# A change to a kernel

A Trainium2 kernel in raw Bass. Each change is traced through the code before it is run; then its result is given, and at the end why.

## The inputs

The reference program's inputs, by name, type and shape:

~~~text
L0_attn_x: float32 [8, 512, 128]
L0_attn_W_in: float32 [128, 1056]
L0_attn_A_log: float32 [32]
L0_attn_dt_bias: float32 [32]
L0_attn_B_norm_bias: float32 [1, 64]
L0_attn_C_norm_bias: float32 [1, 64]
L0_attn_W_out: float32 [256, 128]
L0_ffn_W_r: float32 [128, 128]
L0_ffn_W_k: float32 [128, 128]
L0_ffn_W_v: float32 [128, 128]
L0_ffn_mu_r: float32 [128]
L0_ffn_mu_k: float32 [128]
~~~

## The kernel

This version passes the check below. Parts that the changes do not touch are left out, as marked.

~~~python
from contextlib import ExitStack
import numpy as np
import concourse.bass as bass
from concourse import mybir
F32 = mybir.dt.float32
I32 = mybir.dt.int32
ALU = mybir.AluOpType
ACT = mybir.ActivationFunctionType
AX_X = mybir.AxisListType.X
B, T, D = 8, 512, 128
L = 64
NC_ = T // L
NQ = B // 2
NT = NC_ * NQ
H, P, R, N = 32, 8, 2, 64
DI = H * P
G3 = R + 1
O_BC, O_Z, O_X, O_S = 0, G3 * N, G3 * N + DI, G3 * N + DI + DI * R
NS = 3 * H
WCOLS = O_S + NS
AK = 8
MAX_A = 68.0 / (0.5 * L / 2)
EPS_LN, EPS_RMS = 1e-5, 1e-6
SCALE2_INV = float(N * R)
MAGIC = 1.5 * 2.0 ** 23
TWO_PI_HI = 6.28125
TWO_PI_LO = float(2 * np.pi - 6.28125)
PI_IN = 3.1415925
MOM = 6
FLAG_AT = 6
LA_AT, B_AT, PRE_AT, EG_AT, ANG_AT = 5, 8, 17, 20, 28
F_AT, TABLES_AT = 10, 15
P_B, P_CUM, P_F, P_S = 2, 4, 6, 8
FAC_POW = MOM + 3
CONSTS = ["ident", "strict", "tri", "ones", "centre", "late", "early", "shift", "edge", "hot"]
# ... lines 36 to 52 left out
    return np.concatenate([mats[n] for n in CONSTS], axis=1).astype(np.float32)
def build(nc, x, w_in, a_log, dt_bias, bc_bias, w_out, w_r, w_k, w_v, mu, consts, out, force_general=False):
    ctx = ExitStack()
    with ctx:
        def sb(name, *shape, dt=F32):
            return ctx.enter_context(nc.sbuf_tensor(name, list(shape), dt))
        def sem(name):
            return ctx.enter_context(nc.semaphore(name))
        def at(buf, i):
            if isinstance(i, int):
                return buf[:, i, :]
            return buf[:, bass.ds(i, 1), :].rearrange("p a n -> p (a n)")
        def wait_past(eng, semaphore, value):
            if not isinstance(value, int) or value > 0:
                eng.wait_ge(semaphore, value)
        def steps(eng, n, body, first=1):
            for k in range(first):
                body(k)
            with eng.Fori(first, n) as k:
                body(k)
        x_all = sb("x_all", 128, NT, D)
        xnT_all = sb("xnT_all", 128, NT, 128)
        o_all = sb("o_all", 128, NT, D)
        w_sb = sb("w_sb", 128, WCOLS)
        cm = sb("cm", 128, len(CONSTS), 128)
# ... lines 78 to 83 left out
        dtb_sb = sb("dtb_sb", 128, H)
        negA = sb("negA", 128, H)
# ... lines 86 to 88 left out
        small = sb("small", 128, NT, NS)
        dt_all = sb("dt_all", 128, NT, H)
        g_all = sb("g_all", 128, NT, H)
        b_all = sb("b_all", 128, NT, H)
        la_all = sb("la_all", 128, NT, H)
        ec_all = sb("ec_all", 128, NT, H)
        eg_all = sb("eg_all", 128, NT, H)
        f_all = sb("f_all", 128, NT, H)
        cs_all = sb("cs_all", 128, NT, 4 * H)
# ... lines 98 to 101 left out
        halfn = sb("halfn", 128, 8)
        epst = sb("epst", 128, 4)
        one = sb("one", 128, 1)
        bank = [ctx.enter_context(nc.psum_tensor(f"bank{n}", [128, 512], F32)) for n in range(8)]
        def c_(name):
            return cm[:, CONSTS.index(name), :]
        s_x = [sem(f"x_loaded{k}") for k in range(4)]
        s_w = sem("w_in_loaded")
        s_w2 = sem("other_weights_loaded")
        s_a = sem("decay_inputs_loaded")
        s_c = sem("consts_loaded")
        s_ones = sem("fills_done")
        prep = sem("prep_vector")
        bn8 = sb("bn8", 128, AK, 6)
        mo8 = sb("mo8", 128, 6, AK)
        rs8 = sb("rs8", 128, AK)
        xn8 = sb("xn8", 128, AK, D)
        xt8 = sb("xt8", 128, AK, 128)
        a_st, a_mo, a_rs, a_xn, a_tr, a_ev, a_mm, a_sm = (sem(n) for n in (
            "a_stats", "a_moments", "a_rstd", "a_normed", "a_transposed", "a_evacuated", "a_projected", "a_small"))
        v2, s2, p2 = sem("tables_vector"), sem("tables_scalar"), sem("tables_tensor")
        mean8 = sem("a_means")
        halfpi = sb("halfpi", 128, 1)
        mdt = sb("mdt", 128, NT)
        def scratch(n):
            return o_all[:].rearrange("p t d -> p (t d)")[:, n * NT * H:(n + 1) * NT * H]\
                .rearrange("p (t h) -> p t h", h=H)
        pre3 = scratch(0)
        turns = scratch(1)
        ang = scratch(2)
        ang_in = scratch(3)
        def flat(buf):
            return buf[:].rearrange("p t h -> p (t h)")
        xt = sb("xt", 128, 2, 128)
# ... lines 136 to 169 left out
        S = {n: sem(n) for n in names}
        G = {n: sem("g_" + n) for n in ("oh x1k fk_ps fk_sb s1 y_ps yk p_ps st zero done".split())}
# ... lines 172 to 190 left out
        C = {n: sem("c_" + n) for n in cnames}
# ... lines 192 to 194 left out
        def chunks(eng, body):
            for k in range(2):
                body(k, k % 2)
            with eng.Fori(1, NC_ // 2 - 1) as cc:
                for par in range(2):
                    body(cc * 2 + par, par)
            for k in range(NC_ - 2, NC_ + 2):
                body(k, k % 2)
# ... lines 203 to 208 left out
        def moments(dve, stats, mo, n, chain, base, eps):
            n = n if isinstance(n, slice) else slice(0, n)
            even, odd = stats[:, n, 1], stats[:, n, 4]
            nc.vector.tensor_tensor(mo[:, 0, n], even, odd, ALU.add).then_inc(chain, 1)
            nc.vector.tensor_tensor(mo[:, 1, n], even, odd, ALU.subtract).then_inc(chain, 1)
            nc.vector.tensor_tensor(mo[:, 2, n], stats[:, n, 2], stats[:, n, 5], ALU.add).then_inc(chain, 1)
            dve.wait_ge(chain, base + 2)
            nc.vector.tensor_tensor(mo[:, 3, n], mo[:, 1, n], mo[:, 1, n], ALU.mult).then_inc(chain, 1)
            dve.wait_ge(chain, base + 4)
            nc.vector.scalar_tensor_tensor(out=mo[:, 4, n], in0=mo[:, 3, n], scalar=float(D // 4),
                                           in1=mo[:, 2, n], op0=ALU.mult, op1=ALU.add).then_inc(chain, 1)
            dve.wait_ge(chain, base + 5)
            nc.vector.tensor_scalar(mo[:, 5, n], mo[:, 4, n], 1.0 / D, float(eps), ALU.mult, ALU.add).then_inc(chain, 1)
        block = ctx.enter_context(nc.Block())
        @block.sync
        def _(sp_):
            for k in range(NC_ // 2):
                for h in range(2):
                    for q in range(0, NQ, 1):
                        (sp_ if q % 2 else sp_).dma_start(
                            x_all[64 * h:64 * h + 64, 8 * k + q:8 * k + q + 5:4, :],
                            x[2 * q + h, 2 * k * L:2 * (k + 1) * L, :].rearrange("(c l) d -> l c d", l=L),
                        ).then_inc(s_x[k], 16)
            with sp_.Fori(0, NC_) as c:
                sp_.wait_ge(C["outv"], (c + 1) * NQ)
                for h in range(2):
                    sp_.dma_start(
                        out.rearrange("(q h) (c l) d -> h c l q d", h=2, l=L)[h, bass.ds(c, 1)]
                        .rearrange("a l q d -> (a l) q d"),
                        o_all[64 * h:64 * h + 64, bass.ds(c * NQ, NQ)]).then_inc(stored, 16)
            sp_.wait_ge(stored, 2 * 16 * NC_)
        @block.gpsimd
        def _(pool):
            for dst, src in ((wo_sb[:], w_out.rearrange("(k p) n -> p k n", p=128)), (wr_sb[:], w_r), (wk_sb[:], w_k),
                             (wv_sb[:], w_v), (mu_sb[:], mu), (bcb_sb[:], bc_bias.partition_broadcast(128))):
                pool.dma_start(dst, src).then_inc(s_w2, 16)
            nc.gpsimd.memset(halfn[:], -0.5).then_inc(s_ones, 1)
            nc.gpsimd.memset(epst[:], EPS_RMS).then_inc(s_ones, 1)
            nc.gpsimd.memset(one[:], 1.0).then_inc(s_ones, 1)
            nc.gpsimd.memset(st[:], 0.0).then_inc(S["st_zero"], 1)
            nc.gpsimd.memset(dup[:], 0.0).then_inc(S["st_zero"], 1)
            nc.gpsimd.memset(curT[:, 1], 0.0).then_inc(S["st_zero"], 1)
            pool.wait_ge(s_ones, 3)
            with pool.Fori(0, NT // AK) as k:
                pool.wait_ge(a_mo, (k + 1) * MOM)
                nc.gpsimd.tensor_tensor(rs8[:], mo8[:, 5, :], halfn[:, 0:AK], ALU.pow).then_inc(a_rs, 1)
            def early(n, par):
                pool.wait_ge(S["bc_ready"], n + 1)
                pool.wait_ge(S["cb_ready"], n)
                nc.gpsimd.tensor_tensor(prod[:], bc[:, par, 0:R * N].rearrange("p (r n) -> p r n", r=R),
                                        bc[:, par, R * N:].unsqueeze(1).broadcast_to([128, R, N]),
                                        ALU.mult).then_inc(S["prod_ready"], 1)
                pool.wait_ge(S["sq_done"], n + 1)
                nc.gpsimd.tensor_tensor(mse[:], msb[:, par], epst[:, 0:R], ALU.add).then_inc(S["mse_ready"], 1)
                pool.wait_ge(S["mse_ready"], n + 1)
                nc.gpsimd.tensor_tensor(rb[:, par], mse[:], halfn[:, 0:R], ALU.pow).then_inc(S["rb_ready"], 1)
                pool.wait_ge(S["rb_ready"], n + 1)
                if not isinstance(n, int) or n >= 2:
                    pool.wait_ge(S["x1_ready"], n - 1)
                nc.gpsimd.tensor_tensor(wx[:, par], at(eg_all, n).unsqueeze(2).broadcast_to([128, H, R]),
                                        rb[:, par].unsqueeze(1).broadcast_to([128, H, R]),
                                        ALU.mult).then_inc(S["w_ready"], 1)
                pool.wait_ge(S["cb_ready"], n + 1)
                if not isinstance(n, int) or n >= 2:
                    pool.wait_ge(S["d1_ready"], n - 1)
                nc.gpsimd.tensor_tensor(cbr[:, par], cb[:], rb[:, par], ALU.mult).then_inc(S["cbr_ready"], 1)
                pool.wait_ge(S["d1_ready"], n + 1)
                if not isinstance(n, int) or n >= 2:
                    pool.wait_ge(S["ys_ready"], n - 1)
                nc.gpsimd.tensor_tensor(dg[:, par].rearrange("p (h e) -> p h e", e=P),
                                        d1[:].rearrange("p (h e) -> p h e", e=P),
                                        at(g_all, n).unsqueeze(2).broadcast_to([128, H, P]),
                                        ALU.mult).then_inc(S["dg_ready"], 1)
# ... lines 282 to 322 left out
            def chunk(k, par):
# ... lines 324 to 328 left out
                nc.gpsimd.tensor_tensor(frs[:, n], fmo[:, 5, n], halfn[:, n], ALU.pow).then_inc(C["pow"], 1)
                if has(k):
                    wait_past(pool, C["r_ps"], k)
                    nc.gpsimd.tensor_tensor(prevT[:, :, 0:1], curT[:, 1 - par, :, L - 1:L],
                                            one[:].unsqueeze(1).broadcast_to([128, B, 1]), ALU.mult).then_inc(C["carried"], 1)
                if isinstance(k, int) and k < 2:
                    for c in range(3 * k + 2, 3 * k + 5):
# ... lines 336 to 338 left out
        def _(act):
            act.dma_start(negA[:], a_log.partition_broadcast(128)).then_inc(s_a, 16)
            act.dma_start(dtb_sb[:], dt_bias.partition_broadcast(128)).then_inc(s_a, 16)
            act.dma_start(cm[:], consts.rearrange("p (n m) -> p n m", m=128)).then_inc(s_c, 16)
            act.dma_start(w_sb[:, O_S:], w_in[:, O_S:]).then_inc(s_w, 16)
            act.dma_start(w_sb[:, 0:O_S], w_in[:, 0:O_S]).then_inc(s_w, 16)
            act.wait_ge(s_a, 32)
            nc.scalar.activation(negA[:], negA[:], ACT.Exp).then_inc(s2, 1)
            def first_phase(k):
                for j in range(2):
                    act.wait_ge(a_tr, k * 2 + j + 1)
                    wait_past(act, a_mm, k * 2 + j)
                    nc.scalar.activation(xt8[:, 4 * j:4 * j + 4], bank[j][:], ACT.Copy).then_inc(a_ev, 1)
                for j in range(2):
                    act.wait_ge(a_ev, k * 2 + j + 1)
                    nc.scalar.activation(xnT_all[:, bass.ds(k * AK + 4 * j, 4)], xt8[:, 4 * j:4 * j + 4],
                                         ACT.Copy).then_inc(a_sm, 1)
                    act.wait_ge(a_mm, k * 2 + j + 1)
                    nc.scalar.activation(small[:, bass.ds(k * AK + 4 * j, 4)],
                                         bank[2 + j][:, 0:4 * NS].rearrange("p (t s) -> p t s", t=4),
                                         ACT.Copy).then_inc(a_sm, 1)
            steps(act, NT // AK, first_phase)
            act.wait_ge(v2, 1)
            nc.scalar.activation(dt_all[:], dt_all[:], ACT.Exp).then_inc(s2, 1)
            act.wait_ge(a_sm, 4 * NT // AK)
            nc.scalar.activation(b_all[:], small[:, :, H:2 * H], ACT.Tanh, scale=0.5).then_inc(s2, 1)
            act.wait_ge(v2, 2)
            nc.scalar.activation(dt_all[:], dt_all[:], ACT.Ln).then_inc(s2, 1)
            act.wait_ge(prep, FLAG_AT)
            for j in range(2):
                act.wait_ge(p2, P_CUM)
                nc.scalar.activation(ec_all[:, 16 * j:16 * j + 16].rearrange("p t h -> p (t h)"), bank[j][:],
                                     ACT.Exp, scale=flag[:, 0:1]).then_inc(s2, 1)
                nc.scalar.activation(eg_all[:, 16 * j:16 * j + 16].rearrange("p t h -> p (t h)"), bank[j][:],
                                     ACT.Exp, scale=flag[:, 1:2]).then_inc(s2, 1)
            for j in range(2):
                act.wait_ge(p2, P_F)
                nc.scalar.activation(f_all[:, 16 * j:16 * j + 16].rearrange("p t h -> p (t h)"), bank[2 + j][:],
                                     ACT.Exp).then_inc(s2, 1)
            nc.scalar.activation(b_all[:], la_all[:], ACT.Exp).then_inc(s2, 1)
            act.wait_ge(v2, ANG_AT)
            for slot, src, scale, bias in ((0, turns, -1.0, halfpi[:, 0:1]), (3, turns, -1.0, halfpi[:, 0:1]),
                                           (2, ang_in, 1.0, 0.0), (1, ang_in, -1.0, 0.0)):
                nc.scalar.activation(cs_all[:, :, slot * H:slot * H + H], src[:], ACT.Sin, scale=scale,
                                     bias=bias).then_inc(s2, 1)
            def copy_in(n, par):
                if not isinstance(n, int) or n >= 2:
                    act.wait_ge(S["x_ps"], n - 1)
                nc.scalar.activation(xt[:, par], at(xnT_all, n), ACT.Copy).then_inc(S["xt_copied"], 1)
            def squares(n, par):
                act.wait_ge(S["bc_ready"], n + 1)
                if not isinstance(n, int) or n >= 2:
                    act.wait_ge(S["rb_ready"], n - 1)
                act.wait_ge(S["sq_done"], n)
                for r in range(R):
                    nc.scalar.activation(junk[:, r * N:r * N + N], bank[0][:, r * N:r * N + N], ACT.Square,
                                         scale=float(N) ** -0.5, accum_out=msb[:, par, r:r + 1])
                nc.scalar.activation(junk[:, R * N:], bank[0][:, R * N:G3 * N], ACT.Square, scale=float(N) ** -0.5,
                                     accum_out=at(csq_all, n)).then_inc(S["sq_done"], 1)
            def gates(n, par):
                act.wait_ge(S["x_ps"], n + 1)
# ... lines 400 to 426 left out
            def late_o(i):
                act.wait_ge(S["o_ps"], i + 1)
                nc.scalar.activation(at(o_all, i), bank[7][:, 0:D], ACT.Copy).then_inc(S["o_sb"], 1)
# ... lines 430 to 445 left out
            copy_in(0, 0)
            copy_in(1, 1)
# ... lines 448 to 462 left out
            def chunk(k, par):
# ... lines 464 to 481 left out
                if has(k):
# ... lines 483 to 490 left out
                    nc.scalar.activation(th[:].rearrange("p q d -> p (q d)"), bank[2][:], ACT.Tanh,
                                         scale=0.5).then_inc(C["th"], 1)
            chunks(act, chunk)
        @block.tensor
        def _(pe):
            pe.wait_ge(s_c, 16)
            pe.wait_ge(s_w, 32)
            def first_phase(k):
                for j in range(2):
                    wait_past(pe, a_ev, k * 2 + j)
                    for t in range(4 * j, 4 * j + 4):
                        pe.wait_ge(a_xn, k * AK + t + 1)
                        mm = nc.tensor.transpose(bank[j][:, (t % 4) * 128:(t % 4) * 128 + 128], xn8[:, t], c_("ident"))
                    mm.then_inc(a_tr, 1)
                for j in range(2):
                    pe.wait_ge(a_ev, k * 2 + j + 1)
                    wait_past(pe, a_sm, (k * 2 + j) * 2)
                    for t in range(4 * j, 4 * j + 4):
                        mm = nc.tensor.matmul(bank[2 + j][:, (t % 4) * NS:(t % 4) * NS + NS], xt8[:, t], w_sb[:, O_S:],
                                              start=True, stop=True)
                    mm.then_inc(a_mm, 1)
            steps(pe, NT // AK, first_phase)
            pe.wait_ge(a_sm, 4 * NT // AK)
            pe.wait_ge(v2, B_AT)
            bf = b_all[:].rearrange("p t h -> p (t h)")
            lf = la_all[:].rearrange("p t h -> p (t h)")
            E = NQ * H
            for j in range(2):
# ... lines 519 to 521 left out
                nc.tensor.matmul(bank[4 + j][:, 0:w], c_("edge"), bf[:, 512 * j + E:512 * j + E + w], start=False,
                                 stop=True, skip_group_check=True).then_inc(p2, 1)
            pe.wait_ge(v2, LA_AT)
            for j in range(2):
                nc.tensor.matmul(bank[j][:], c_("centre"), lf[:, 512 * j:512 * j + 512], start=True,
                                 stop=True).then_inc(p2, 1)
            for j in range(2):
                nc.tensor.matmul(bank[2 + j][:], c_("late"), lf[:, 512 * j:512 * j + 512], start=True, stop=False,
                                 skip_group_check=True)
                w = 512 if j == 0 else 512 - E
                nc.tensor.matmul(bank[2 + j][:, 0:w], c_("early"), lf[:, 512 * j + E:512 * j + E + w], start=False,
                                 stop=True, skip_group_check=True).then_inc(p2, 1)
            pe.wait_ge(v2, PRE_AT)
            mt, pre = flat(dt_all), flat(pre3)
            for j in range(2):
                nc.tensor.matmul(bank[6 + j][:], c_("tri"), mt[:, 512 * j:512 * j + 512], start=True, stop=False)
                nc.tensor.matmul(bank[6 + j][:], c_("ones"), pre[:, 512 * j:512 * j + 512], start=False,
                                 stop=True).then_inc(p2, 1)
            def project(n, par):
                pe.wait_ge(S["xt_copied"], n + 1)
                pe.wait_ge(S["z_silu"], n)
                nc.tensor.matmul(bank[0][:, 0:O_X], xt[:, par], w_sb[:, 0:O_X], start=True, stop=True)\
                    .then_inc(S["zbc_ps"], 1)
                pe.wait_ge(S["x_silu"], n)
                nc.tensor.matmul(bank[1][:], xt[:, par], w_sb[:, O_X:O_S], start=True, stop=True)\
                    .then_inc(S["x_ps"], 1)
            def turn(n, par):
                pe.wait_ge(S["dup1"], n + 1)
# ... lines 550 to 597 left out
            def y_turn(i, par):
                pe.wait_ge(S["y_ready"], i + 1)
                pe.wait_ge(S["yt_sb"], i)
                for k in range(2):
                    mm = nc.tensor.transpose(bank[6][:, k * 128:k * 128 + 128], y[:, par, k * 128:k * 128 + 128],
                                             c_("ident"))
                mm.then_inc(S["yt_ps"], 1)
            def y_out(i):
                pe.wait_ge(S["yt_sb"], i + 1)
                pe.wait_ge(S["o_sb"], i)
                for k in range(2):
                    mm = nc.tensor.matmul(bank[7][:, 0:D], yt[:, k], wo_sb[:, k], start=(k == 0), stop=(k == 1))
                mm.then_inc(S["o_ps"], 1)
# ... lines 611 to 641 left out
            pe.wait_ge(prep, FLAG_AT)
            pe.wait_ge(s2, F_AT)
            fl = pe.value_load(flag_i[0:1, 0:1], min_val=0, max_val=1)
            with pe.If(fl > 0):
# ... lines 646 to 680 left out
        def _(dve):
            vec = nc.vector
            dve.wait_ge(s2, 1)
            vec.tensor_reduce(flag[:, 2:3], negA[:], AX_X, ALU.max).then_inc(prep, 1)
            dve.wait_ge(prep, 1)
            vec.tensor_scalar(flag[:, 0:1], flag[:, 2:3], -1.0 if force_general else MAX_A, None, ALU.is_le)\
                .then_inc(prep, 1)
            dve.wait_ge(prep, 2)
            vec.tensor_scalar(flag[:, 1:2], flag[:, 0:1], -1.0, None, ALU.mult).then_inc(prep, 1)
            vec.tensor_copy(flag_i[:], flag[:, 0:1]).then_inc(prep, 1)
            vec.tensor_scalar(negA[:], negA[:], -1.0, None, ALU.mult).then_inc(prep, 1)
            vec.memset(halfpi[:], float(np.pi / 2)).then_inc(prep, 1)
            dve.wait_ge(s_w2, 16 * 6)
            vec.tensor_scalar(one_less_mu[:], mu_sb[:], -1.0, 1.0, ALU.mult, ALU.add).then_inc(s_mix, 1)
            for n, (w_, m) in enumerate(((wk_sb, 1), (wr_sb, 0))):
                vec.tensor_scalar(w_cur[:, n], w_[:], mu_sb[:, m:m + 1], None, ALU.mult).then_inc(s_mix, 1)
            vec.tensor_scalar(wv_half[:], wv_sb[:], 0.5, None, ALU.mult).then_inc(s_mix, 1)
            dve.wait_ge(s_mix, 1)
            for n, (w_, m) in enumerate(((wk_sb, 1), (wr_sb, 0))):
                vec.tensor_scalar(w_prev[:, n], w_[:], one_less_mu[:, m:m + 1], None, ALU.mult).then_inc(s_mix, 1)
            for k4 in range(4):
                dve.wait_ge(s_x[k4], 16 * 8)
            def first_phase(k):
                for t in range(AK):
                    vec.bn_stats(bn8[:, t], at(x_all, k * AK + t)).then_inc(a_st, 1)
                dve.wait_ge(a_st, (k + 1) * AK)
                wait_past(dve, a_rs, k)
                moments(dve, bn8, mo8, AK, a_mo, k * MOM, EPS_LN)
                vec.tensor_scalar(mo8[:, 1, :], mo8[:, 0, :], 0.5, None, ALU.mult).then_inc(mean8, 1)
                dve.wait_ge(mean8, k + 1)
                dve.wait_ge(a_rs, k + 1)
                wait_past(dve, a_tr, k * 2)
                for t in range(AK):
                    vec.tensor_scalar(xn8[:, t], at(x_all, k * AK + t), mo8[:, 1, t:t + 1], rs8[:, t:t + 1],
                                      ALU.subtract, ALU.mult).then_inc(a_xn, 1)
            steps(dve, NT // AK, first_phase)
            chain = [0]
            def link(ins):
                chain[0] += 1
                ins.then_inc(v2, 1)
                return chain[0]
            dve.wait_ge(a_sm, 4 * NT // AK)
            dve.wait_ge(s_a, 32)
            dve.wait_ge(prep, FLAG_AT)
            link(vec.tensor_tensor(dt_all[:], small[:, :, 0:H], dtb_sb[:].unsqueeze(1).broadcast_to([128, NT, H]), ALU.add))
            dve.wait_ge(s2, 2)
            link(vec.tensor_scalar(dt_all[:], dt_all[:], 1e9, 1.0, ALU.min, ALU.add))
            dve.wait_ge(s2, 4)
            link(vec.tensor_scalar(dt_all[:], dt_all[:], 1e-4, 0.5, ALU.max, ALU.min))
            link(vec.tensor_scalar(b_all[:], b_all[:], 0.5, 0.5, ALU.mult, ALU.add))
            dve.wait_ge(v2, 3)
            la = link(vec.tensor_tensor(la_all[:], dt_all[:], negA[:].unsqueeze(1).broadcast_to([128, NT, H]), ALU.mult))
            assert la == LA_AT
            dve.wait_ge(v2, 4)
            link(vec.tensor_tensor(g_all[:], b_all[:], dt_all[:], ALU.mult))
            link(vec.tensor_reduce(mdt[:], dt_all[:], AX_X, ALU.add))
            dve.wait_ge(v2, 6)
            assert link(vec.tensor_tensor(b_all[:], dt_all[:], g_all[:], ALU.subtract)) == B_AT
            dve.wait_ge(v2, B_AT)
            mt3 = dt_all
            link(vec.scalar_tensor_tensor(out=mt3[:], in0=small[:, :, 2 * H:], scalar=1.0 / H,
                                          in1=mdt[:].unsqueeze(2).broadcast_to([128, NT, H]), op0=ALU.mult, op1=ALU.mult))
            link(vec.memset(pre3[:, 0:NQ], 0.0))
            for c in range(1, NC_):
                dve.wait_ge(v2, chain[0])
                n = link(vec.tensor_tensor(pre3[:, NQ * c:NQ * c + NQ], pre3[:, NQ * c - NQ:NQ * c],
                                           mt3[:, NQ * c - NQ:NQ * c], ALU.add))
            assert n == PRE_AT, n
            dve.wait_ge(s2, 10)
            dve.wait_ge(p2, P_B)
            for j in range(2):
                link(vec.tensor_tensor(flat(turns)[:, 512 * j:512 * j + 512], bank[4 + j][:],
                                       flat(g_all)[:, 512 * j:512 * j + 512], ALU.add))
            dve.wait_ge(v2, chain[0])
            assert link(vec.tensor_tensor(eg_all[:], turns[:], eg_all[:], ALU.mult)) == EG_AT
            dve.wait_ge(p2, P_S)
            dve.wait_ge(v2, EG_AT)
            for j in range(2):
                link(vec.tensor_scalar(flat(turns)[:, 512 * j:512 * j + 512], bank[6 + j][:], float(1 / (2 * np.pi)),
                                       MAGIC, ALU.mult, ALU.add))
            dve.wait_ge(v2, chain[0])
            link(vec.tensor_scalar(turns[:], turns[:], MAGIC, None, ALU.subtract))
            dve.wait_ge(v2, chain[0])
            for j in range(2):
                cols = slice(512 * j, 512 * j + 512)
                link(vec.scalar_tensor_tensor(out=flat(ang)[:, cols], in0=flat(turns)[:, cols], scalar=-TWO_PI_HI,
                                              in1=bank[6 + j][:], op0=ALU.mult, op1=ALU.add))
            dve.wait_ge(v2, chain[0])
            link(vec.scalar_tensor_tensor(out=ang[:], in0=turns[:], scalar=-TWO_PI_LO, in1=ang[:], op0=ALU.mult,
                                          op1=ALU.add))
            dve.wait_ge(v2, chain[0])
            link(vec.scalar_tensor_tensor(out=turns[:], in0=ang[:], scalar=-1.0, in1=ang[:], op0=ALU.mult, op1=ALU.max))
            n = link(vec.tensor_scalar(ang_in[:], ang[:], -PI_IN, PI_IN, ALU.max, ALU.min))
            assert n == ANG_AT, n
            def early(n, par, general):
                dve.wait_ge(S["zbc_ps"], n + 1)
                if not isinstance(n, int) or n >= 2:
# ... lines 778 to 780 left out
                vec.tensor_tensor(rot[:], bc[:, par].rearrange("p (g a n) -> p g a n", g=G3, a=2).unsqueeze(3)
                                  .broadcast_to([128, G3, 2, 2, H]),
                                  at(cs_all, n).rearrange("p (a j n) -> p a j n", a=2, j=2).unsqueeze(1)
                                  .broadcast_to([128, G3, 2, 2, H]), ALU.mult).then_inc(S["rotated"], 1)
                dve.wait_ge(S["prod_ready"], n + 1)
                vec.tensor_reduce(cb[:], prod[:], AX_X, ALU.add).then_inc(S["cb_ready"], 1)
# ... lines 787 to 836 left out
                    vec.tensor_scalar(oh[:, 0], c_("ones"), hot, None, ALU.mult).then_inc(G["oh"], 1)
# ... lines 838 to 963 left out
def kernel(L0_attn_x, L0_attn_W_in, L0_attn_A_log, L0_attn_dt_bias, L0_attn_B_norm_bias, L0_attn_C_norm_bias,
# ... lines 965 to 985 left out
    args = [nc.dram_tensor(n, a.shape, mybir.dt.from_np(a.dtype), kind="ExternalInput").ap() for n, a in arrays.items()]
    out = nc.dram_tensor("out", (B, T, D), F32, kind="ExternalOutput").ap()
# ... lines 988 to 991 left out
~~~

## The check

Each version is built for the chip and then run in the instruction-level simulator with its race detector on. The run must end, and the outputs must be finite and agree with the reference within bounds. A version can fail by a data race, a semaphore race, a deadlock, NaN or inf, wrong values, a read of memory that it has not written, or a refusal by the build. The simulator fills memory that was never written with NaN and refuses most reads of bytes that still belong to an earlier tile.

## Change 1, to the kernel above

~~~diff
--- before.py
+++ after.py
@@ -28,9 +28,10 @@
 PI_IN = 3.1415925
 MOM = 6
 FLAG_AT = 6
-LA_AT, B_AT, PRE_AT, EG_AT, ANG_AT = 5, 8, 17, 20, 28
-F_AT, TABLES_AT = 10, 15
-P_B, P_CUM, P_F, P_S = 2, 4, 6, 8
+S_A, S_LN, S_CUM, F_AT, TABLES_AT = 1, 3, 7, 9, 18
+MIN_AT, SIG_AT, CLIP_AT, LA_AT, MT_AT, PRE_AT, ANG_AT, EG_AT = 2, 3, 5, 7, 9, 17, 29, 32
+G_AT, B_AT = 2, 4
+P_CUM, P_S, P_F, P_B = 2, 4, 6, 8
 FAC_POW = MOM + 3
 CONSTS = ["ident", "strict", "tri", "ones", "centre", "late", "early", "shift", "edge", "hot"]
 def constants():
@@ -86,7 +87,7 @@
         bcb_sb = sb("bcb_sb", 128, G3 * N)
         flag = sb("flag", 128, 4)
         flag_i = sb("flag_i", 128, 1, dt=I32)
-        small = sb("small", 128, NT, NS)
+        th_all = sb("th_all", 128, NT, H)
         dt_all = sb("dt_all", 128, NT, H)
         g_all = sb("g_all", 128, NT, H)
         b_all = sb("b_all", 128, NT, H)
@@ -106,21 +107,22 @@
         def c_(name):
             return cm[:, CONSTS.index(name), :]
         s_x = [sem(f"x_loaded{k}") for k in range(4)]
-        s_w = sem("w_in_loaded")
+        s_w, s_wp = sem("w_scalars_loaded"), sem("w_in_loaded")
         s_w2 = sem("other_weights_loaded")
         s_a = sem("decay_inputs_loaded")
-        s_c = sem("consts_loaded")
+        s_c, s_c2 = sem("identity_loaded"), sem("consts_loaded")
         s_ones = sem("fills_done")
         prep = sem("prep_vector")
-        bn8 = sb("bn8", 128, AK, 6)
-        mo8 = sb("mo8", 128, 6, AK)
-        rs8 = sb("rs8", 128, AK)
+        bn8 = sb("bn8", 128, 2, AK, 6)
+        mo8 = sb("mo8", 128, 2, 6, AK)
+        mean8 = sb("mean8", 128, 2, AK)
+        rs8 = sb("rs8", 128, 2, AK)
         xn8 = sb("xn8", 128, AK, D)
         xt8 = sb("xt8", 128, AK, 128)
-        a_st, a_mo, a_rs, a_xn, a_tr, a_ev, a_mm, a_sm = (sem(n) for n in (
-            "a_stats", "a_moments", "a_rstd", "a_normed", "a_transposed", "a_evacuated", "a_projected", "a_small"))
-        v2, s2, p2 = sem("tables_vector"), sem("tables_scalar"), sem("tables_tensor")
-        mean8 = sem("a_means")
+        a_st, a_mo, a_me, a_rs, a_xn, a_tr, a_ev, a_mm, a_sm, a_kept, a_dt, a_exp = (sem(n) for n in (
+            "a_stats", "a_moments", "a_means", "a_rstd", "a_normed", "a_transposed", "a_evacuated", "a_projected",
+            "a_lam_theta", "a_kept", "a_dt", "a_exp"))
+        v2, s2, p2, g2 = (sem("tables_" + n) for n in ("vector", "scalar", "tensor", "pool"))
         halfpi = sb("halfpi", 128, 1)
         mdt = sb("mdt", 128, NT)
         def scratch(n):
@@ -130,6 +132,7 @@
         turns = scratch(1)
         ang = scratch(2)
         ang_in = scratch(3)
+        wsum = pre3
         def flat(buf):
             return buf[:].rearrange("p t h -> p (t h)")
         xt = sb("xt", 128, 2, 128)
@@ -222,13 +225,10 @@
         block = ctx.enter_context(nc.Block())
         @block.sync
         def _(sp_):
-            for k in range(NC_ // 2):
+            for c in range(NC_):
                 for h in range(2):
-                    for q in range(0, NQ, 1):
-                        (sp_ if q % 2 else sp_).dma_start(
-                            x_all[64 * h:64 * h + 64, 8 * k + q:8 * k + q + 5:4, :],
-                            x[2 * q + h, 2 * k * L:2 * (k + 1) * L, :].rearrange("(c l) d -> l c d", l=L),
-                        ).then_inc(s_x[k], 16)
+                    sp_.dma_start(x_all[64 * h:64 * h + 64, NQ * c:NQ * c + NQ, :],
+                                  x.rearrange("(q h) (c l) d -> h c l q d", h=2, l=L)[h, c]).then_inc(s_x[c // 2], 16)
             with sp_.Fori(0, NC_) as c:
                 sp_.wait_ge(C["outv"], (c + 1) * NQ)
                 for h in range(2):
@@ -249,9 +249,19 @@
             nc.gpsimd.memset(dup[:], 0.0).then_inc(S["st_zero"], 1)
             nc.gpsimd.memset(curT[:, 1], 0.0).then_inc(S["st_zero"], 1)
             pool.wait_ge(s_ones, 3)
-            with pool.Fori(0, NT // AK) as k:
+            for k in range(NT // AK):
                 pool.wait_ge(a_mo, (k + 1) * MOM)
-                nc.gpsimd.tensor_tensor(rs8[:], mo8[:, 5, :], halfn[:, 0:AK], ALU.pow).then_inc(a_rs, 1)
+                if k >= 2:
+                    pool.wait_ge(a_xn, (k - 1) * AK)
+                nc.gpsimd.tensor_tensor(rs8[:, k % 2], mo8[:, k % 2, 5, :], halfn[:, 0:AK], ALU.pow).then_inc(a_rs, 1)
+            for j in range(2):
+                t = slice(16 * j, 16 * j + 16)
+                pool.wait_ge(v2, CLIP_AT - 1 + j)
+                nc.gpsimd.tensor_tensor(g_all[:, t], b_all[:, t], dt_all[:, t], ALU.mult).then_inc(g2, 1)
+            for j in range(2):
+                t = slice(16 * j, 16 * j + 16)
+                pool.wait_ge(g2, 1 + j)
+                nc.gpsimd.tensor_tensor(b_all[:, t], dt_all[:, t], g_all[:, t], ALU.subtract).then_inc(g2, 1)
             def early(n, par):
                 pool.wait_ge(S["bc_ready"], n + 1)
                 pool.wait_ge(S["cb_ready"], n)
@@ -337,54 +347,69 @@
             chunks(pool, chunk)
         @block.scalar
         def _(act):
+            act.dma_start(cm[:, 0], consts[:, 0:128]).then_inc(s_c, 16)
+            act.dma_start(w_sb[:, O_S:], w_in[:, O_S:]).then_inc(s_w, 16)
             act.dma_start(negA[:], a_log.partition_broadcast(128)).then_inc(s_a, 16)
             act.dma_start(dtb_sb[:], dt_bias.partition_broadcast(128)).then_inc(s_a, 16)
-            act.dma_start(cm[:], consts.rearrange("p (n m) -> p n m", m=128)).then_inc(s_c, 16)
-            act.dma_start(w_sb[:, O_S:], w_in[:, O_S:]).then_inc(s_w, 16)
-            act.dma_start(w_sb[:, 0:O_S], w_in[:, 0:O_S]).then_inc(s_w, 16)
+            act.dma_start(cm[:, 1:], consts[:, 128:].rearrange("p (n m) -> p n m", m=128)).then_inc(s_c2, 16)
+            act.dma_start(w_sb[:, 0:O_S], w_in[:, 0:O_S]).then_inc(s_wp, 16)
             act.wait_ge(s_a, 32)
             nc.scalar.activation(negA[:], negA[:], ACT.Exp).then_inc(s2, 1)
+            def copy_in(n, par):
+                if not isinstance(n, int) or n >= 2:
+                    act.wait_ge(S["x_ps"], n - 1)
+                nc.scalar.activation(xt[:, par], at(xnT_all, n), ACT.Copy).then_inc(S["xt_copied"], 1)
+            def lam_theta(k, j):
+                act.wait_ge(a_mm, k * 2 + j + 1)
+                ps = bank[2 + j][:, 0:4 * NS].rearrange("p (t s) -> p t s", t=4)
+                t = bass.ds(k * AK + 4 * j, 4)
+                nc.scalar.activation(b_all[:, t], ps[:, :, H:2 * H], ACT.Tanh, scale=0.5).then_inc(a_sm, 1)
+                nc.scalar.activation(th_all[:, t], ps[:, :, 2 * H:], ACT.Copy).then_inc(a_sm, 1)
+            def exp_dt(k):
+                act.wait_ge(a_dt, (k + 1) * 2)
+                dt = dt_all[:, bass.ds(k * AK, AK)]
+                nc.scalar.activation(dt, dt, ACT.Exp).then_inc(a_exp, 1)
             def first_phase(k):
                 for j in range(2):
                     act.wait_ge(a_tr, k * 2 + j + 1)
-                    wait_past(act, a_mm, k * 2 + j)
+                    wait_past(act, a_mm, k * 2 + j - 1)
+                    wait_past(act, a_kept, k * 2 + j - 1)
                     nc.scalar.activation(xt8[:, 4 * j:4 * j + 4], bank[j][:], ACT.Copy).then_inc(a_ev, 1)
                 for j in range(2):
                     act.wait_ge(a_ev, k * 2 + j + 1)
                     nc.scalar.activation(xnT_all[:, bass.ds(k * AK + 4 * j, 4)], xt8[:, 4 * j:4 * j + 4],
-                                         ACT.Copy).then_inc(a_sm, 1)
-                    act.wait_ge(a_mm, k * 2 + j + 1)
-                    nc.scalar.activation(small[:, bass.ds(k * AK + 4 * j, 4)],
-                                         bank[2 + j][:, 0:4 * NS].rearrange("p (t s) -> p t s", t=4),
-                                         ACT.Copy).then_inc(a_sm, 1)
+                                         ACT.Copy).then_inc(a_kept, 1)
+                    lam_theta(k, j)
+                if not (isinstance(k, int) and k == 0):
+                    exp_dt(k - 1)
             steps(act, NT // AK, first_phase)
-            act.wait_ge(v2, 1)
-            nc.scalar.activation(dt_all[:], dt_all[:], ACT.Exp).then_inc(s2, 1)
-            act.wait_ge(a_sm, 4 * NT // AK)
-            nc.scalar.activation(b_all[:], small[:, :, H:2 * H], ACT.Tanh, scale=0.5).then_inc(s2, 1)
-            act.wait_ge(v2, 2)
-            nc.scalar.activation(dt_all[:], dt_all[:], ACT.Ln).then_inc(s2, 1)
+            exp_dt(NT // AK - 1)
+            for j in range(2):
+                act.wait_ge(v2, MIN_AT - 1 + j)
+                dt = dt_all[:, 16 * j:16 * j + 16]
+                nc.scalar.activation(dt, dt, ACT.Ln).then_inc(s2, 1)
             act.wait_ge(prep, FLAG_AT)
             for j in range(2):
-                act.wait_ge(p2, P_CUM)
+                act.wait_ge(p2, P_CUM - 1 + j)
                 nc.scalar.activation(ec_all[:, 16 * j:16 * j + 16].rearrange("p t h -> p (t h)"), bank[j][:],
                                      ACT.Exp, scale=flag[:, 0:1]).then_inc(s2, 1)
                 nc.scalar.activation(eg_all[:, 16 * j:16 * j + 16].rearrange("p t h -> p (t h)"), bank[j][:],
                                      ACT.Exp, scale=flag[:, 1:2]).then_inc(s2, 1)
-            for j in range(2):
-                act.wait_ge(p2, P_F)
+            copy_in(0, 0)
+            copy_in(1, 1)
+            for j in range(2):
+                act.wait_ge(p2, P_F - 1 + j)
                 nc.scalar.activation(f_all[:, 16 * j:16 * j + 16].rearrange("p t h -> p (t h)"), bank[2 + j][:],
                                      ACT.Exp).then_inc(s2, 1)
+            act.wait_ge(p2, P_B)
             nc.scalar.activation(b_all[:], la_all[:], ACT.Exp).then_inc(s2, 1)
-            act.wait_ge(v2, ANG_AT)
-            for slot, src, scale, bias in ((0, turns, -1.0, halfpi[:, 0:1]), (3, turns, -1.0, halfpi[:, 0:1]),
-                                           (2, ang_in, 1.0, 0.0), (1, ang_in, -1.0, 0.0)):
-                nc.scalar.activation(cs_all[:, :, slot * H:slot * H + H], src[:], ACT.Sin, scale=scale,
-                                     bias=bias).then_inc(s2, 1)
-            def copy_in(n, par):
-                if not isinstance(n, int) or n >= 2:
-                    act.wait_ge(S["x_ps"], n - 1)
-                nc.scalar.activation(xt[:, par], at(xnT_all, n), ACT.Copy).then_inc(S["xt_copied"], 1)
+            for j in range(2):
+                act.wait_ge(v2, ANG_AT - 6 + 6 * j)
+                t = slice(16 * j, 16 * j + 16)
+                for slot, src, scale, bias in ((0, turns, -1.0, halfpi[:, 0:1]), (3, turns, -1.0, halfpi[:, 0:1]),
+                                               (2, ang_in, 1.0, 0.0), (1, ang_in, -1.0, 0.0)):
+                    nc.scalar.activation(cs_all[:, t, slot * H:slot * H + H], src[:, t], ACT.Sin, scale=scale,
+                                         bias=bias).then_inc(s2, 1)
             def squares(n, par):
                 act.wait_ge(S["bc_ready"], n + 1)
                 if not isinstance(n, int) or n >= 2:
@@ -443,8 +468,6 @@
                     copy_in(i + 2, par)
                 if behind:
                     late_o(i - 1)
-            copy_in(0, 0)
-            copy_in(1, 1)
             act.wait_ge(S["st_zero"], 3)
             squares(0, 0)
             gates(0, 0)
@@ -494,49 +517,53 @@
         @block.tensor
         def _(pe):
             pe.wait_ge(s_c, 16)
-            pe.wait_ge(s_w, 32)
+            pe.wait_ge(s_w, 16)
             def first_phase(k):
                 for j in range(2):
-                    wait_past(pe, a_ev, k * 2 + j)
+                    wait_past(pe, a_ev, k * 2 + j - 1)
                     for t in range(4 * j, 4 * j + 4):
                         pe.wait_ge(a_xn, k * AK + t + 1)
                         mm = nc.tensor.transpose(bank[j][:, (t % 4) * 128:(t % 4) * 128 + 128], xn8[:, t], c_("ident"))
                     mm.then_inc(a_tr, 1)
                 for j in range(2):
                     pe.wait_ge(a_ev, k * 2 + j + 1)
-                    wait_past(pe, a_sm, (k * 2 + j) * 2)
+                    wait_past(pe, a_sm, (k * 2 + j - 1) * 2)
+                    wait_past(pe, a_dt, k * 2 + j - 1)
                     for t in range(4 * j, 4 * j + 4):
                         mm = nc.tensor.matmul(bank[2 + j][:, (t % 4) * NS:(t % 4) * NS + NS], xt8[:, t], w_sb[:, O_S:],
                                               start=True, stop=True)
                     mm.then_inc(a_mm, 1)
             steps(pe, NT // AK, first_phase)
+            pe.wait_ge(s_c2, 16)
+            lf = la_all[:].rearrange("p t h -> p (t h)")
+            bf = b_all[:].rearrange("p t h -> p (t h)")
+            E = NQ * H
+            for j in range(2):
+                pe.wait_ge(v2, LA_AT - 1 + j)
+                nc.tensor.matmul(bank[j][:], c_("centre"), lf[:, 512 * j:512 * j + 512], start=True,
+                                 stop=True).then_inc(p2, 1)
+            pe.wait_ge(v2, MT_AT)
+            mt, pre = flat(th_all), flat(pre3)
+            for j in range(2):
+                nc.tensor.matmul(bank[6 + j][:], c_("tri"), mt[:, 512 * j:512 * j + 512], start=True, stop=False)
+                pe.wait_ge(v2, PRE_AT)
+                nc.tensor.matmul(bank[6 + j][:], c_("ones"), pre[:, 512 * j:512 * j + 512], start=False,
+                                 stop=True).then_inc(p2, 1)
             pe.wait_ge(a_sm, 4 * NT // AK)
-            pe.wait_ge(v2, B_AT)
-            bf = b_all[:].rearrange("p t h -> p (t h)")
-            lf = la_all[:].rearrange("p t h -> p (t h)")
-            E = NQ * H
+            pe.wait_ge(a_dt, 2 * NT // AK)
+            for j in range(2):
+                nc.tensor.matmul(bank[2 + j][:], c_("late"), lf[:, 512 * j:512 * j + 512], start=True, stop=False,
+                                 skip_group_check=True)
+                w = 512 if j == 0 else 512 - E
+                nc.tensor.matmul(bank[2 + j][:, 0:w], c_("early"), lf[:, 512 * j + E:512 * j + E + w], start=False,
+                                 stop=True, skip_group_check=True).then_inc(p2, 1)
+            pe.wait_ge(g2, B_AT)
             for j in range(2):
                 nc.tensor.matmul(bank[4 + j][:], c_("shift"), bf[:, 512 * j:512 * j + 512], start=True, stop=False,
                                  skip_group_check=True)
                 w = 512 if j == 0 else 512 - E
                 nc.tensor.matmul(bank[4 + j][:, 0:w], c_("edge"), bf[:, 512 * j + E:512 * j + E + w], start=False,
                                  stop=True, skip_group_check=True).then_inc(p2, 1)
-            pe.wait_ge(v2, LA_AT)
-            for j in range(2):
-                nc.tensor.matmul(bank[j][:], c_("centre"), lf[:, 512 * j:512 * j + 512], start=True,
-                                 stop=True).then_inc(p2, 1)
-            for j in range(2):
-                nc.tensor.matmul(bank[2 + j][:], c_("late"), lf[:, 512 * j:512 * j + 512], start=True, stop=False,
-                                 skip_group_check=True)
-                w = 512 if j == 0 else 512 - E
-                nc.tensor.matmul(bank[2 + j][:, 0:w], c_("early"), lf[:, 512 * j + E:512 * j + E + w], start=False,
-                                 stop=True, skip_group_check=True).then_inc(p2, 1)
-            pe.wait_ge(v2, PRE_AT)
-            mt, pre = flat(dt_all), flat(pre3)
-            for j in range(2):
-                nc.tensor.matmul(bank[6 + j][:], c_("tri"), mt[:, 512 * j:512 * j + 512], start=True, stop=False)
-                nc.tensor.matmul(bank[6 + j][:], c_("ones"), pre[:, 512 * j:512 * j + 512], start=False,
-                                 stop=True).then_inc(p2, 1)
             def project(n, par):
                 pe.wait_ge(S["xt_copied"], n + 1)
                 pe.wait_ge(S["z_silu"], n)
@@ -639,6 +666,7 @@
                 y_turn(NT - 1, (NT - 1) % 2)
                 y_out(NT - 1)
             pe.wait_ge(s_w2, 16 * 6)
+            pe.wait_ge(s_wp, 16)
             pe.wait_ge(prep, FLAG_AT)
             pe.wait_ge(s2, F_AT)
             fl = pe.value_load(flag_i[0:1, 0:1], min_val=0, max_val=1)
@@ -680,7 +708,34 @@
         @block.vector
         def _(dve):
             vec = nc.vector
-            dve.wait_ge(s2, 1)
+            def first_stats(k):
+                dve.wait_ge(s_x[k], 64)
+                for t in range(AK):
+                    vec.bn_stats(bn8[:, k % 2, t], x_all[:, k * AK + t]).then_inc(a_st, 1)
+                dve.wait_ge(a_st, (k + 1) * AK)
+                moments(dve, bn8[:, k % 2], mo8[:, k % 2], AK, a_mo, k * MOM, EPS_LN)
+                vec.tensor_scalar(mean8[:, k % 2], mo8[:, k % 2, 0, :], 0.5, None, ALU.mult).then_inc(a_me, 1)
+            def biased_dt(k):
+                for j in range(2):
+                    t = slice(k * AK + 4 * j, k * AK + 4 * j + 4)
+                    dve.wait_ge(a_sm, 2 * (k * 2 + j + 1))
+                    vec.tensor_tensor(dt_all[:, t], bank[2 + j][:, 0:4 * NS].rearrange("p (t s) -> p t s", t=4)[:, :, 0:H],
+                                      dtb_sb[:].unsqueeze(1).broadcast_to([128, 4, H]), ALU.add).then_inc(a_dt, 1)
+            first_stats(0)
+            dve.wait_ge(s_a, 32)
+            for k in range(NT // AK):
+                if k + 1 < NT // AK:
+                    first_stats(k + 1)
+                dve.wait_ge(a_me, k + 1)
+                dve.wait_ge(a_rs, k + 1)
+                if k >= 1:
+                    dve.wait_ge(a_tr, k * 2)
+                for t in range(AK):
+                    vec.tensor_scalar(xn8[:, t], x_all[:, k * AK + t], mean8[:, k % 2, t:t + 1], rs8[:, k % 2, t:t + 1],
+                                      ALU.subtract, ALU.mult).then_inc(a_xn, 1)
+                if k >= 1:
+                    biased_dt(k - 1)
+            dve.wait_ge(s2, S_A)
             vec.tensor_reduce(flag[:, 2:3], negA[:], AX_X, ALU.max).then_inc(prep, 1)
             dve.wait_ge(prep, 1)
             vec.tensor_scalar(flag[:, 0:1], flag[:, 2:3], -1.0 if force_general else MAX_A, None, ALU.is_le)\
@@ -698,80 +753,64 @@
             dve.wait_ge(s_mix, 1)
             for n, (w_, m) in enumerate(((wk_sb, 1), (wr_sb, 0))):
                 vec.tensor_scalar(w_prev[:, n], w_[:], one_less_mu[:, m:m + 1], None, ALU.mult).then_inc(s_mix, 1)
-            for k4 in range(4):
-                dve.wait_ge(s_x[k4], 16 * 8)
-            def first_phase(k):
-                for t in range(AK):
-                    vec.bn_stats(bn8[:, t], at(x_all, k * AK + t)).then_inc(a_st, 1)
-                dve.wait_ge(a_st, (k + 1) * AK)
-                wait_past(dve, a_rs, k)
-                moments(dve, bn8, mo8, AK, a_mo, k * MOM, EPS_LN)
-                vec.tensor_scalar(mo8[:, 1, :], mo8[:, 0, :], 0.5, None, ALU.mult).then_inc(mean8, 1)
-                dve.wait_ge(mean8, k + 1)
-                dve.wait_ge(a_rs, k + 1)
-                wait_past(dve, a_tr, k * 2)
-                for t in range(AK):
-                    vec.tensor_scalar(xn8[:, t], at(x_all, k * AK + t), mo8[:, 1, t:t + 1], rs8[:, t:t + 1],
-                                      ALU.subtract, ALU.mult).then_inc(a_xn, 1)
-            steps(dve, NT // AK, first_phase)
             chain = [0]
-            def link(ins):
+            def link(ins, value=None):
                 chain[0] += 1
                 ins.then_inc(v2, 1)
+                assert value in (None, chain[0]), (value, chain[0])
                 return chain[0]
+            tiles_of = lambda j: slice(16 * j, 16 * j + 16)
+            for j in range(2):
+                if j == 1:
+                    biased_dt(NT // AK - 1)
+                dve.wait_ge(a_exp, 2 * j + 2)
+                dt = dt_all[:, tiles_of(j)]
+                link(vec.tensor_scalar(dt, dt, 1e9, 1.0, ALU.min, ALU.add), MIN_AT - 1 + j)
             dve.wait_ge(a_sm, 4 * NT // AK)
-            dve.wait_ge(s_a, 32)
-            dve.wait_ge(prep, FLAG_AT)
-            link(vec.tensor_tensor(dt_all[:], small[:, :, 0:H], dtb_sb[:].unsqueeze(1).broadcast_to([128, NT, H]), ALU.add))
-            dve.wait_ge(s2, 2)
-            link(vec.tensor_scalar(dt_all[:], dt_all[:], 1e9, 1.0, ALU.min, ALU.add))
-            dve.wait_ge(s2, 4)
-            link(vec.tensor_scalar(dt_all[:], dt_all[:], 1e-4, 0.5, ALU.max, ALU.min))
-            link(vec.tensor_scalar(b_all[:], b_all[:], 0.5, 0.5, ALU.mult, ALU.add))
-            dve.wait_ge(v2, 3)
-            la = link(vec.tensor_tensor(la_all[:], dt_all[:], negA[:].unsqueeze(1).broadcast_to([128, NT, H]), ALU.mult))
-            assert la == LA_AT
-            dve.wait_ge(v2, 4)
-            link(vec.tensor_tensor(g_all[:], b_all[:], dt_all[:], ALU.mult))
+            link(vec.tensor_scalar(b_all[:], b_all[:], 0.5, 0.5, ALU.mult, ALU.add), SIG_AT)
+            dve.wait_ge(v2, SIG_AT)
+            for j in range(2):
+                dve.wait_ge(s2, S_LN - 1 + j)
+                dt = dt_all[:, tiles_of(j)]
+                link(vec.tensor_scalar(dt, dt, 1e-4, 0.5, ALU.max, ALU.min), CLIP_AT - 1 + j)
+            for j in range(2):
+                dve.wait_ge(v2, CLIP_AT - 1 + j)
+                link(vec.tensor_tensor(la_all[:, tiles_of(j)], dt_all[:, tiles_of(j)],
+                                       negA[:].unsqueeze(1).broadcast_to([128, 16, H]), ALU.mult), LA_AT - 1 + j)
             link(vec.tensor_reduce(mdt[:], dt_all[:], AX_X, ALU.add))
-            dve.wait_ge(v2, 6)
-            assert link(vec.tensor_tensor(b_all[:], dt_all[:], g_all[:], ALU.subtract)) == B_AT
-            dve.wait_ge(v2, B_AT)
-            mt3 = dt_all
-            link(vec.scalar_tensor_tensor(out=mt3[:], in0=small[:, :, 2 * H:], scalar=1.0 / H,
-                                          in1=mdt[:].unsqueeze(2).broadcast_to([128, NT, H]), op0=ALU.mult, op1=ALU.mult))
+            dve.wait_ge(v2, LA_AT + 1)
+            link(vec.scalar_tensor_tensor(out=th_all[:], in0=th_all[:], scalar=1.0 / H,
+                                          in1=mdt[:].unsqueeze(2).broadcast_to([128, NT, H]), op0=ALU.mult,
+                                          op1=ALU.mult), MT_AT)
             link(vec.memset(pre3[:, 0:NQ], 0.0))
             for c in range(1, NC_):
                 dve.wait_ge(v2, chain[0])
                 n = link(vec.tensor_tensor(pre3[:, NQ * c:NQ * c + NQ], pre3[:, NQ * c - NQ:NQ * c],
-                                           mt3[:, NQ * c - NQ:NQ * c], ALU.add))
+                                           th_all[:, NQ * c - NQ:NQ * c], ALU.add))
             assert n == PRE_AT, n
-            dve.wait_ge(s2, 10)
-            dve.wait_ge(p2, P_B)
-            for j in range(2):
-                link(vec.tensor_tensor(flat(turns)[:, 512 * j:512 * j + 512], bank[4 + j][:],
+            for j in range(2):
+                cols = slice(512 * j, 512 * j + 512)
+                tf, af, inf = flat(turns)[:, cols], flat(ang)[:, cols], flat(ang_in)[:, cols]
+                dve.wait_ge(p2, P_S - 1 + j)
+                link(vec.tensor_scalar(tf, bank[6 + j][:], float(1 / (2 * np.pi)), MAGIC, ALU.mult, ALU.add))
+                dve.wait_ge(v2, chain[0])
+                link(vec.tensor_scalar(tf, tf, MAGIC, None, ALU.subtract))
+                dve.wait_ge(v2, chain[0])
+                link(vec.scalar_tensor_tensor(out=af, in0=tf, scalar=-TWO_PI_HI, in1=bank[6 + j][:], op0=ALU.mult,
+                                              op1=ALU.add))
+                dve.wait_ge(v2, chain[0])
+                link(vec.scalar_tensor_tensor(out=af, in0=tf, scalar=-TWO_PI_LO, in1=af, op0=ALU.mult, op1=ALU.add))
+                dve.wait_ge(v2, chain[0])
+                link(vec.scalar_tensor_tensor(out=tf, in0=af, scalar=-1.0, in1=af, op0=ALU.mult, op1=ALU.max))
+                n = link(vec.tensor_scalar(inf, af, -PI_IN, PI_IN, ALU.max, ALU.min))
+                assert n == ANG_AT - 6 + 6 * j, n
+            dve.wait_ge(s2, S_CUM)
+            for j in range(2):
+                dve.wait_ge(p2, P_B - 1 + j)
+                link(vec.tensor_tensor(flat(wsum)[:, 512 * j:512 * j + 512], bank[4 + j][:],
                                        flat(g_all)[:, 512 * j:512 * j + 512], ALU.add))
             dve.wait_ge(v2, chain[0])
-            assert link(vec.tensor_tensor(eg_all[:], turns[:], eg_all[:], ALU.mult)) == EG_AT
-            dve.wait_ge(p2, P_S)
-            dve.wait_ge(v2, EG_AT)
-            for j in range(2):
-                link(vec.tensor_scalar(flat(turns)[:, 512 * j:512 * j + 512], bank[6 + j][:], float(1 / (2 * np.pi)),
-                                       MAGIC, ALU.mult, ALU.add))
-            dve.wait_ge(v2, chain[0])
-            link(vec.tensor_scalar(turns[:], turns[:], MAGIC, None, ALU.subtract))
-            dve.wait_ge(v2, chain[0])
-            for j in range(2):
-                cols = slice(512 * j, 512 * j + 512)
-                link(vec.scalar_tensor_tensor(out=flat(ang)[:, cols], in0=flat(turns)[:, cols], scalar=-TWO_PI_HI,
-                                              in1=bank[6 + j][:], op0=ALU.mult, op1=ALU.add))
-            dve.wait_ge(v2, chain[0])
-            link(vec.scalar_tensor_tensor(out=ang[:], in0=turns[:], scalar=-TWO_PI_LO, in1=ang[:], op0=ALU.mult,
-                                          op1=ALU.add))
-            dve.wait_ge(v2, chain[0])
-            link(vec.scalar_tensor_tensor(out=turns[:], in0=ang[:], scalar=-1.0, in1=ang[:], op0=ALU.mult, op1=ALU.max))
-            n = link(vec.tensor_scalar(ang_in[:], ang[:], -PI_IN, PI_IN, ALU.max, ALU.min))
-            assert n == ANG_AT, n
+            link(vec.tensor_tensor(eg_all[:], wsum[:], eg_all[:], ALU.mult), EG_AT)
             def early(n, par, general):
                 dve.wait_ge(S["zbc_ps"], n + 1)
                 if not isinstance(n, int) or n >= 2:
~~~

### Trace

1. Hunks in order.
- Constants: new counts for s2, v2, g2, p2.
- `small` is replaced by `th_all` [128,32,32].
- `s_w`/`s_wp` and `s_c`/`s_c2` are split; `bn8`, `mo8`, `mean8`, `rs8` get two slots; new semaphores `a_me`, `a_kept`, `a_dt`, `a_exp`, `g2`.
- `wsum` aliases `pre3`.
- x loads: 16 DMAs, 4 per `s_x`.
- Pool: pow into `rs8[:, k%2]`; `g_all` and `b_all` products move here.
- Scalar: DMA order; `lam_theta` reads bank[2+j]; `exp_dt`; looser `a_mm` waits; halves; `copy_in(0/1)` earlier.
- Tensor: looser waits; table matmuls reordered; `s_wp` wait.
- Vector: `first_stats`, `biased_dt`; the prep block moves after the first phase; new v2 chain; `dve.wait_ge(prep, FLAG_AT)` is removed.

2. Counts. v2: min 1,2; sigmoid 3; clip 4,5; la 6,7; mdt 8; th 9; memset 10; prefix 11..17; angles 18..23 and 24..29; wsum 30,31; eg 32. All match the constants. s2: negA Exp 1; Ln 2,3; ec/eg 4..7; f 8,9; b 10; Sin 11..18. These match S_LN=3, S_CUM=7, F_AT=9, TABLES_AT=18. p2: centre 1,2; tri/ones 3,4; late/early 5,6; shift/edge 7,8. g2: 1,2 then 3,4. No count disagrees.

3. x loads. c=0,1 fill tiles 0..7 and increment `s_x[0]` 4×16=64; c=6,7 fill 24..31 on `s_x[3]`. `first_stats(k)` waits for 64, the full total. The same holds for `s_c` 16, `s_w` 16, `s_a` 32, `s_c2` 16, `s_wp` 16. `s_wp` is waited before the branch where `project` would read `w_sb[:, 0:O_S]`; the call sites are left out.

4. Slot reuse in the statistics. `first_stats(2)` rewrites `bn8[:,0]`, last read by moments of trip 0. Before it the vector engine waited `a_mo` ≥ 11 inside trip 1's moments and `a_rs` ≥ 1, which follows pool's `a_mo` ≥ 6. `mo8[:,0,5]` was read by pool pow 0, covered by `a_rs` ≥ 1. `mo8[:,0,0]` was read by the mean op, covered by `a_me` ≥ 1. `mean8[:,0]` is rewritten after the xn ops of trip 0 and after waits `a_st` ≥ 24 and `a_mo` ≥ 17 on later vector instructions. The mean op reads `mo8[..,0]` (count base+1) after the wait at base+5. Pool rewrites `rs8[:,0]` at k=2 behind `a_xn` ≥ 8, and slot 1 at k=3 behind 16. Closed.

5. First-phase banks. Transposes into bank[j] at trip k wait `a_ev` ≥ 2k+j-1: k=1 gives 1 and 2, the copies of trip 0; k=3 gives 5 and 6. The `xt8` half j write waits `a_mm` and `a_kept` ≥ 2k+j-1, both readers of trip k-1. Matmuls into bank[2+j] wait `a_sm` ≥ (2k+j-1)·2 and `a_dt` ≥ 2k+j-1: k=1,j=0 gives 2 and 1; k=3,j=1 gives 12 and 6. Do the scalar and vector engines read one bank together? The Trainium skill, "PSUM — Partial Sum Buffer", counts read against read as a collision. `biased_dt` waits `a_sm` ≥ 2(2k+j+1), after both scalar reads of that bank, so they do not overlap.

6. Can the first phase deadlock? Vector trip 1: xn(1) needs `a_tr` 2; `biased_dt(0)` needs `a_sm` 2,4, which scalar trip 0 gives from matmuls of trip 0. Tensor trip 1 needs `a_dt` 1,2, given then. `exp_dt(0)` needs `a_dt` 2. At the end `a_exp` ≥ 2 comes in scalar trip 2; `biased_dt(3)` gives `a_dt` 8; `exp_dt(3)` gives `a_exp` 4. Every wait is reachable. `dt_all` goes add, Exp, min (`a_exp`), Ln (`v2`), clip (`s2`), each half with its wait.

7. The removed `dve.wait_ge(prep, FLAG_AT)`. Prep count 5 is `vec.tensor_scalar(negA[:], negA[:], -1.0, None, ALU.mult)`. Its reader is the la product, `negA[:].unsqueeze(1).broadcast_to([128, 16, H])`. The vector engine now waits on `prep` only for 1 and 2. Is the read still ordered after the write? After prep 5 the engine waits `s_mix` ≥ 1, incremented by the `one_less_mu` op, then `v2` ≥ SIG_AT and `v2` ≥ 4 right before la; all are completions of later vector instructions. The Trainium skill, "VectorE: DVE Perf Modes", warns that a same-engine read after write is stale without a semaphore, and that a semaphore or an intervening op removes it; here there are semaphore waits and many ops between. A cross-engine edge through `prep` does not exist, since `act.wait_ge(prep, FLAG_AT)` comes after the Ln ops. The order rests on the engine's own later completions, which is a small residual risk.

8. Pool products. `g_all` half j waits `v2` ≥ 4+j. It reads clipped `dt_all` and `b_all` from count 3, and the vector engine waited `v2` ≥ 3 before count 4. The `b_all` rewrite waits `g2` ≥ 1+j, covering its own read and write. `dt_all` is only read afterwards. All operands are SBUF, legal for GpSimd. The shift/edge matmuls wait `g2` ≥ 4; the scalar overwrite of `b_all` waits `p2` ≥ 8. `g_all` reaches the wsum add through `p2` ≥ 7, behind `g2` 4.

9. Table banks. Centre into bank[j]: the last scalar read (`a_ev` 7,8) was waited by tensor trip 3. `ec/eg` wait `p2` ≥ 1+j. tri reads `th_all` after `v2` ≥ 9; its writers are scalar (`a_sm` 16, waited by vector before count 3) and count 9. The prefix adds read `th_all` behind `v2` ≥ 10. ones reads `pre3` behind 17. late/early into bank[2+j] wait `a_sm` 16 and `a_dt` 8, and `la_all` count 7 was waited at centre. Each group opens with `start=True` in its own bank.

10. The `wsum` alias. It overwrites `pre3`, read by matmuls with p2 3,4 and by prefix adds; the write waits `p2` ≥ 7. `turns` is no longer shared with it, and Sin reads of half 0 (`v2` ≥ 23) touch columns apart from half 1's writes.

11. Entry to the main phase. `project` writes bank[0] and bank[1] behind `s2` ≥ 9, past the ec/eg reads 4..7 and the f reads of banks 2,3. `copy_in(0/1)` read `xnT_all` tiles 0,1, written at `a_kept` 1, which scalar trip 1 waited. Vector reads banks 4,5 at counts 30,31 and banks 6,7 up to 26; `late_o` overwrites the scratch in `o_all`, read by Sin and eg. The waits on EG_AT and TABLES_AT, `late`, and most of `turn` and of the vector `early`, are left out. The printed vector `early` follows count 32 in program order and gates `cb_ready` and `rotated`.

12. Space shrinks: `small` took 12,288 bytes per partition, `th_all` takes 4,096, and the doubled statistics add under 500. Eight more semaphores are added net; the total cannot be formed. The new PSUM reads have one PSUM input each and fp32 SBUF outputs.

13. Weighing. No printed line gives a certain fault. The riskiest access is the la read of `negA` without the `prep` wait, closed by `dve.wait_ge(s_mix, 1)` and `dve.wait_ge(v2, CLIP_AT - 1 + j)`. Next come the unseen main-phase waits for banks 4..7 and the scratch. If anything fails, a data race is most likely; the forecast is a pass.

Verdict before the run: it passes the check (chance of passing: 62 in 100).

### Result

The version passed the check.

## Why change 1 passed

A near version failed with a data race:

~~~text
PsumBankConflict: PSUM bank conflict (core 0): DVE READ(bank2) and the earlier Activation READ(bank2) both use PSUM bank 2, partitions 0-31, and nothing orders them: the earlier instruction is Activation instruction #12 and engine DVE is only synchronized with Activation instructions through #8.
Prior Instruction I-888 : ACT Activation out=[dt.float32@th_all_set:[[1024, 128], [1, 128]]] in=[dt.float32@bank2_set+64:[[512, 128], [96, 4], [1, 32]], 0, 1, 0] func=ActivationFunctionType.Copy  update:S[a_lam_theta]++1
[cut]
~~~

From that version to this one:

~~~diff
--- before.py
+++ after.py
@@ -719,5 +719,5 @@
                 for j in range(2):
                     t = slice(k * AK + 4 * j, k * AK + 4 * j + 4)
-                    dve.wait_ge(a_mm, k * 2 + j + 1)
+                    dve.wait_ge(a_sm, 2 * (k * 2 + j + 1))
                     vec.tensor_tensor(dt_all[:, t], bank[2 + j][:, 0:4 * NS].rearrange("p (t s) -> p t s", t=4)[:, :, 0:H],
                                       dtb_sb[:].unsqueeze(1).broadcast_to([128, 4, H]), ALU.add).then_inc(a_dt, 1)
~~~

The easiest place to break was `bank[2 + j]` in the first phase. The old kernel had one reader, the ScalarE copy into `small`. The change gives it two: `lam_theta` on ScalarE (columns `H:2 * H` and `2 * H:` of each tile) and `biased_dt` on VectorE (columns `0:H`).

The rule comes from the Trainium skill, "PSUM — Partial Sum Buffer": two engines on one bank and quadrant at once collide, reads against reads and disjoint columns included. The message agrees.

The line that keeps it right is `dve.wait_ge(a_sm, 2 * (k * 2 + j + 1))`. `lam_theta` increments `a_sm` once per read, so k=0, j=0 waits for 2 and k=3, j=1 for 16, each time after both ScalarE reads of that bank.

The near version waited `dve.wait_ge(a_mm, k * 2 + j + 1)`, the same count that releases `lam_theta`. That orders both readers after the matmuls but not against each other. The message names I-888, the Copy from `bank2_set+64` (column 2·H = 64) into `th_all`, as Activation instruction #12, with DVE synchronized only through #8. The DVE instruction is cut from the message; it is likely the first add of `biased_dt(0)`. Neither version was run on a chip.

The trace in hindsight. Step 5 decided it: it asked whether two engines read one bank together and closed the question with the `a_sm` wait. Step 13 ranked the `negA` read as riskiest; the near run points to the bank-2 reads instead.

Step 12 is false in "Eight more semaphores are added net". The count is six: `s_wp`, `s_c2`, `a_me`, `a_kept`, `a_dt`, `a_exp` and `g2` make seven, and the `mean8` semaphore goes.

Step 11 rested on left-out lines: the waits on EG_AT and TABLES_AT, `late`, and most of `turn` and of the vector `early`. The pass settles, for the simulator and the branch that ran only, those waits and step 7's doubt over the removed `dve.wait_ge(prep, FLAG_AT)`.

To carry over. When a change in raw Bass gives a PSUM bank a second reading engine, check that one reader is ordered after the other's completion, as by a wait on its count or through an engine that waited for it, not only after the matmul's; disjoint columns of the same bank and quadrant do not help.
